# A change to a kernel

A Trainium2 kernel in Tile for eight cores. Each change is traced through the code before it is run; then its result is given, and at the end why.

## The inputs

From the reference program:

~~~python
kernel_name = 'mk_metaformer_d1_conv_nchw384_r4_7182b7'
~~~

The reference program's inputs, by name, type and shape, before any split over the cores:

~~~text
x: bfloat16 [32, 96, 56, 56]
L0_conv_Wf: bfloat16 [384, 96]
L0_conv_bf: bfloat16 [384]
L0_conv_Wv: bfloat16 [384, 96]
L0_conv_bv: bfloat16 [384]
L0_conv_Wp: bfloat16 [96, 384]
L0_conv_bp: bfloat16 [96]
L0_conv_sim_alpha: bfloat16 [1]
L0_conv_sim_beta: bfloat16 [1]
L0_ffn_W1: bfloat16 [384, 96]
L0_ffn_b1: bfloat16 [384]
L0_ffn_W2: bfloat16 [96, 384]
L0_ffn_b2: bfloat16 [96]
~~~

## The kernel

This version passes the check below.

~~~python
import ml_dtypes
import numpy as np
import concourse.bass as bass
import concourse.tile as tile
from concourse import mybir
from concourse.libnrt import PhysicalAddress, get_dma_mask_from_physical, logical_to_physical_core_id
BF = mybir.dt.bfloat16
F32 = mybir.dt.float32
F16 = mybir.dt.float16
I32 = mybir.dt.int32
I16 = mybir.dt.int16
AF = mybir.ActivationFunctionType
OP = mybir.AluOpType
X = mybir.AxisListType.X
NR = 8
NT = 1568
NQ = 784
TW = 112
GROUPS = list(range(8))
MAGIC = 0x5F3759DF
NTN = 8
B_AT = {6: [(0, 0.3)], 7: [(1, 0.3)], 8: [(2, 0.0), (3, 0.5)], 9: [(4, 0.0), (5, 0.5)], 10: [(6, 0.2), (7, 0.5)]}
C_AT = {8: [(0, 0.1)], 9: [(1, 0.1), (2, 0.4)], 10: [(3, 0.0), (4, 0.1), (5, 0.2)], 11: [(6, 0.0), (7, 0.5)]}
def input_shard_spec():
    return {"x": (None, None, "hbm", None)}
def _bf_table():
    cols = {}
    parts = []
    at = 0
    def put(name, arr):
        nonlocal at
        full = np.zeros((128, arr.shape[1]), np.float32)
        full[: arr.shape[0]] = arr
        cols[name] = (at, at + arr.shape[1])
        at += arr.shape[1]
        parts.append(full)
    put("ident", np.eye(128))
    pool = np.zeros((TW, 7, 16))
    for i in range(7):
        for k in range(TW):
            row, col = 4 * i + k // 28, k % 28
            pool[k, i, (row // 7) * 4 + col // 7] = 1.0
    put("pool", pool.reshape(TW, -1))
    head = np.zeros((128, 3, 8))
    for j in range(3):
        for p in range(128):
            head[p, j, (128 * j + p) // 48] = 1.0
    put("head", head.reshape(128, -1))
    sel = np.zeros((96, 255))
    sel[:, 127] = 1.0
    put("sel", sel)
    put("ones", np.ones((128, 128)))
    return np.concatenate(parts, 1).astype(ml_dtypes.bfloat16), cols
def _f32_table():
    ind1 = np.zeros((128, 76), np.float32)
    ind1[:76] = 1.0 / (76 * 96)
    ind2 = np.zeros((128, 96), np.float32)
    for o in range(95):
        for k in range(95):
            if o // 19 == k // 19:
                ind2[k, o] = 1.0 / (19 * 384)
    return np.concatenate([np.eye(128, dtype=np.float32), ind1, ind2, np.ones((128, 128), np.float32)], 1)
def _sel_table():
    t = np.zeros((8, NR, 2), np.float32)
    for p in range(8):
        for r in range(NR):
            img = 4 * r + p // 2
            g = img // 6
            lo = (4 * r) // 6
            if g < 5:
                t[p, r, g - lo] = 1.0
    return t.reshape(8, NR * 2)
def kernel(tc, ins, outs):
    nc = tc.nc
    out_d = outs[0]
    bft, bcol = _bf_table()
    cb_d = nc.inline_tensor(bft)
    cf_d = nc.inline_tensor(_f32_table())
    cs_d = nc.inline_tensor(_sel_table())
    one_d = nc.inline_tensor(np.ones((1, NT), ml_dtypes.bfloat16))
    scr = nc.dram_tensor("ln_scr", [2 * NR, 28, 56], BF, kind="Internal")
    recv = nc.dram_tensor("recv_buf", [NR, 8, 96, NT], BF, kind="Internal")
    pid_sp = nc.sync.partition_id()
    from contextlib import ExitStack
    with ExitStack() as es:
        es.enter_context(nc.allow_low_precision(reason="bf16 data"))
        es.enter_context(nc.allow_non_contiguous_dma(reason="small weights"))
        const = es.enter_context(tc.sbuf_pool(name="const", bufs=1))
        work = es.enter_context(tc.sbuf_pool(name="work", bufs=2))
        small = es.enter_context(tc.sbuf_pool(name="small", bufs=3))
        keep = es.enter_context(tc.sbuf_pool(name="keep", bufs=1))
        big = es.enter_context(tc.psum_pool(name="big", bufs=2))
        lps = es.enter_context(tc.psum_pool(name="lps", bufs=1))
        smp = es.enter_context(tc.psum_pool(name="smp", bufs=2))
        def bigt():
            return big.tile([128, 1024], F32, name="ps_big")
        def lt():
            return lps.tile([128, 1024], F32, name="ps_l")
        def trt():
            return smp.tile([128, 512], F32, name="ps_sm")[:].bitcast(BF)
        def smt():
            return smp.tile([128, 512], F32, name="ps_sm")
        cb = const.tile([128, bft.shape[1]], BF, name="cb")
        nc.sync.dma_start(out=cb[:], in_=cb_d[:, :])
        c = lambda n: cb[:, bcol[n][0]:bcol[n][1]]
        ident = c("ident")
        poolind = c("pool").rearrange("p (i m) -> p i m", m=16)
        headind = c("head").rearrange("p (j h) -> p j h", h=8)
        sel = c("sel")
        ones = c("ones")
        def load_x(r, after=None):
            xt = keep.tile([96, NT], BF, name=f"xt{r}")
            q = pid_sp // 2
            src = ins["x"][bass.ds(q + 4 * r, 1), :, :, :].rearrange("o c h w -> (o c) (h w)")
            if after is not None:
                nc.vector.tensor_copy(xt[0:1, 0:1], after[0:1, 0:1])
            nc.sync.dma_start(out=xt[:], in_=src)
            return xt
        xts = [None] * NR
        xts[0] = load_x(0)
        wf = const.tile([48, 8, 97], BF, name="wf")
        wv = const.tile([48, 8, 97], BF, name="wv")
        nc.sync.dma_start(out=wf[:, :, 0:96], in_=ins["L0_conv_Wf"][:, :].rearrange("(h p) c -> p h c", p=48))
        nc.scalar.dma_start(out=wf[:, :, 96], in_=ins["L0_conv_bf"][:].rearrange("(h p) -> p h", p=48))
        cf = const.tile([128, 128 + 76 + 96 + 128], F32, name="cf")
        nc.sync.dma_start(out=cf[:], in_=cf_d[:, :])
        identf, ind1, ind2, onesf = cf[:, 0:128], cf[:, 128:204], cf[:, 204:300], cf[:, 300:428]
        nc.sync.dma_start(out=wv[:, :, 0:96], in_=ins["L0_conv_Wv"][:, :].rearrange("(h p) c -> p h c", p=48))
        nc.scalar.dma_start(out=wv[:, :, 96], in_=ins["L0_conv_bv"][:].rearrange("(h p) -> p h", p=48))
        wp = const.tile([96, 384], BF, name="wp")
        nc.sync.dma_start(out=wp[:], in_=ins["L0_conv_Wp"][:, :])
        w1 = const.tile([76, 5, 96], BF, name="w1")
        nc.sync.dma_start(out=w1[:], in_=ins["L0_ffn_W1"][0:380, :].rearrange("(g p) c -> p g c", p=76))
        w2 = const.tile([96, 384], BF, name="w2")
        nc.sync.dma_start(out=w2[:], in_=ins["L0_ffn_W2"][:, :])
        W1T = const.tile([97, 384], BF, name="W1T")
        nc.scalar.dma_start(out=W1T[96:97, :], in_=ins["L0_ffn_b1"][:].unsqueeze(0))
        vec = const.tile([128, 4], BF, name="vec")
        nc.scalar.dma_start(out=vec[0:96, 0:1], in_=ins["L0_conv_bp"][:].unsqueeze(1))
        nc.scalar.dma_start(out=vec[0:96, 1:2], in_=ins["L0_ffn_b2"][:].unsqueeze(1))
        nc.scalar.dma_start(out=vec[:, 2:3], in_=ins["L0_conv_sim_alpha"][:].unsqueeze(0).to_broadcast([128, 1]))
        nc.scalar.dma_start(out=vec[:, 3:4], in_=ins["L0_conv_sim_beta"][:].unsqueeze(0).to_broadcast([128, 1]))
        selt = const.tile([128, NR * 2], F32, name="selt")
        nc.sync.dma_start(out=selt[:], in_=cs_d[bass.ds(pid_sp, 1), :].to_broadcast([128, NR * 2]))
        bp = const.tile([96, 1], F32, name="bp")
        nc.vector.tensor_copy(bp[:], vec[0:96, 0:1])
        b2 = const.tile([96, 1], F32, name="b2")
        nc.vector.tensor_copy(b2[:], vec[0:96, 1:2])
        alpha = const.tile([128, 1], F32, name="alpha")
        nc.vector.tensor_copy(alpha[:], vec[:, 2:3])
        hbeta = const.tile([128, 1], F32, name="hbeta")
        nc.vector.tensor_scalar(hbeta[:], vec[:, 3:4], 0.5, None, op0=OP.mult)
        NB = 2
        xnq = [const.tile([97, NT + 16], BF, name=f"xnq{i}") for i in range(NB)]
        xnT = [const.tile([112, 14 * 98 + 32], BF, name=f"xnT{i}") for i in range(NB)]
        sqb = [const.tile([128, 3, NT + 16], BF, name=f"sqb{i}") for i in range(1)]
        tnb = [const.tile([97, NT], BF, name=f"tnb{i}") for i in range(NTN)]
        bdb = [const.tile([97, 1032], BF, name=f"bdb{i}") for i in range(2)]
        pmb = [const.tile([128, 128], BF, name=f"pmb{i}") for i in range(2)]
        nc.gpsimd.memset(sqb[0][:, :, NT:], 0.0)
        for i in range(NB):
            nc.vector.memset(xnq[i][:, NT:], 0.0)
            nc.sync.dma_start(out=xnq[i][96:97, 0:NT], in_=one_d[:, :])
            nc.gpsimd.memset(xnT[i][:, 13 * 98:], 0.0)
            nc.gpsimd.memset(xnT[i][:, :].rearrange("p (a b) -> p a b", b=2)[:, 48:686:49, 1], 0.0)
        for i in range(2):
            nc.gpsimd.memset(bdb[i][:], 0.0)
            nc.gpsimd.memset(pmb[i][:, 96:], 0.0)
        for i in range(NTN):
            nc.sync.dma_start(out=tnb[i][96:97, :], in_=one_d[:, :])
        WfT = const.tile([97, 384], BF, name="WfT")
        Qm = const.tile([97, 8, 128], BF, name="Qm")
        MT = const.tile([97, 8, 97], BF, name="MT")
        W2T = const.tile([128, 3, 96], BF, name="W2T")
        def center(w, np_, ng, name):
            s = small.tile([np_, ng], F32, name=f"cs_{name}")
            nc.vector.tensor_reduce(s[:], w, axis=X, op=OP.add)
            nc.vector.tensor_scalar(s[:], s[:], -1.0 / 96, None, op0=OP.mult)
            nc.vector.tensor_tensor(w, w, s[:].unsqueeze(2).to_broadcast([np_, ng, 96]), op=OP.add)
        def prep_f():
            center(wf[:, :, 0:96], 48, 8, "wf")
            tr = trt()
            for h in range(8):
                nc.tensor.transpose(tr[0:97, h * 48:h * 48 + 48], wf[:, h, :], ident[0:48, 0:48])
            nc.scalar.copy(WfT[:], tr[0:97, 0:384])
            ps = bigt()
            for h in range(8):
                nc.tensor.matmul(ps[0:97, h * 128:h * 128 + 97], wf[:, h, :], wf[:, h, :], start=True, stop=True)
            nc.vector.memset(Qm[:, :, 97:], 0.0)
            nc.scalar.copy(Qm[:, :, 0:97], ps[0:97, :].rearrange("p (h c) -> p h c", h=8)[:, :, 0:97])
        def prep_v():
            center(wv[:, :, 0:96], 48, 8, "wv")
            tr = trt()
            for h in range(8):
                nc.tensor.transpose(tr[0:48, h * 96:h * 96 + 96], wp[:, h * 48:h * 48 + 48], ident[0:96, 0:96])
            wpT = const.tile([48, 8, 96], BF, name="wpT")
            nc.scalar.copy(wpT[:].rearrange("p h o -> p (h o)"), tr[0:48, 0:768])
            ps = bigt()
            for h in range(8):
                nc.tensor.matmul(ps[0:97, h * 128:h * 128 + 96], wv[:, h, :], wpT[:, h, :], start=True, stop=True)
            nc.gpsimd.memset(MT[:, :, 96:97], 0.0)
            nc.gpsimd.memset(MT[96:97, :, 96:97], 1.0)
            nc.scalar.copy(MT[:, :, 0:96], ps[0:97, :].rearrange("p (h c) -> p h c", h=8)[:, :, 0:96])
        def prep_ffn():
            rs1 = small.tile([76, 5], F32, name="rs1")
            nc.vector.tensor_reduce(rs1[:], w1[:], axis=X, op=OP.add)
            ps = smt()
            nc.tensor.matmul(ps[0:76, 0:5], ind1[0:76, :], rs1[:], start=True, stop=True)
            mn1 = small.tile([76, 5], F32, name="mn1")
            nc.vector.tensor_copy(mn1[:], ps[0:76, 0:5])
            z1 = work.tile([76, 5, 96], F32, name="z1", bufs=1)
            nc.vector.tensor_tensor(z1[:], w1[:], mn1[:].unsqueeze(2).to_broadcast([76, 5, 96]), op=OP.subtract)
            s1 = const.tile([76, 5, 96], BF, name="s1w")
            nc.scalar.activation(s1[:], z1[:], AF.Sign)
            center(s1[:], 76, 5, "w1")
            tr = trt()
            for g in range(5):
                nc.tensor.transpose(tr[0:96, g * 76:g * 76 + 76], s1[:, g, :], ident[0:76, 0:76])
            nc.scalar.copy(W1T[0:96, 0:380], tr[0:96, 0:380])
            nc.vector.memset(W1T[0:96, 380:384], 0.0)
            rs2 = small.tile([96, 1], F32, name="rs2")
            nc.vector.tensor_reduce(rs2[:], w2[:], axis=X, op=OP.add)
            ps = smt()
            nc.tensor.matmul(ps[0:96, 0:1], ind2[0:96, :], rs2[:], start=True, stop=True)
            mn2 = small.tile([96, 1], F32, name="mn2")
            nc.vector.tensor_scalar(mn2[:], ps[0:96, 0:1], -1.0, None, op0=OP.mult)
            s2 = const.tile([96, 384], BF, name="s2w")
            nc.scalar.activation(s2[:], w2[:], AF.Sign, bias=mn2[:])
            tr = trt()
            for j in range(3):
                nc.tensor.transpose(tr[:, j * 96:j * 96 + 96], s2[:, j * 128:j * 128 + 128], ident[0:96, 0:96])
            nc.scalar.copy(W2T[:].rearrange("p j o -> p (j o)"), tr[:, 0:288])
            nc.vector.memset(W2T[:, :, 95:96], 0.0)
        def rsqrt(v, shape, name, out=None):
            n = shape
            y = small.tile(n, F32, name=f"rq_y{name}")
            a = small.tile(n, F32, name=f"rq_a{name}")
            full = tuple(slice(None) for _ in n)
            vi, yi = v.bitcast(I32), y[full].bitcast(I32)
            nc.vector.tensor_scalar(yi, vi, 1, None, op0=OP.logical_shift_right)
            nc.vector.tensor_scalar(yi, yi, -1.0, float(MAGIC), op0=OP.mult, op1=OP.add)
            for it in range(2):
                nc.vector.tensor_tensor(a[full], y[full], y[full], op=OP.mult)
                nc.vector.scalar_tensor_tensor(a[full], a[full], -0.5, v, op0=OP.mult, op1=OP.mult)
                dst = y[full] if (it == 0 or out is None) else out
                nc.vector.scalar_tensor_tensor(dst, a[full], 1.5, y[full], op0=OP.add, op1=OP.mult)
            return y
        def ln_stats(srcs, slots, eps, eng, nm):
            n = 28 * len(srcs)
            sqs = []
            for src in srcs:
                sq = work.tile([96, NT], BF, name="lnsq")
                if eng is None:
                    nc.vector.tensor_tensor(sq[:, 0:1120], src[:, 0:1120], src[:, 0:1120], op=OP.mult)
                    nc.gpsimd.tensor_tensor(sq[:, 1120:], src[:, 1120:], src[:, 1120:], op=OP.mult)
                elif eng is nc.scalar:
                    nc.scalar.activation(sq[:], src, AF.Square)
                else:
                    eng.tensor_tensor(sq[:], src, src, op=OP.mult)
                sqs.append(sq[:])
            st = smt()
            for c0, group in ((56, sqs), (0, srcs)):
                for k, src in enumerate(group):
                    for j in range(28):
                        R = 28 * k + j
                        nc.tensor.matmul(st[:, c0:c0 + 56], sel[0:96, 127 - R:255 - R], src[:, j * 56:j * 56 + 56],
                                         start=R == 0, stop=R == n - 1)
            m2 = small.tile([n, 56], F32, name="m2")
            nc.scalar.activation(m2[:], st[0:n, 0:56], AF.Square, scale=1.0 / 96)
            v = small.tile([n, 56], F32, name="var")
            nc.vector.scalar_tensor_tensor(v[:], st[0:n, 56:112], 1.0 / 96, m2[:], op0=OP.mult, op1=OP.subtract)
            nc.vector.tensor_scalar(v[:], v[:], 0.0, eps, op0=OP.max, op1=OP.add)
            rb = small.tile([n, 56], BF, name="rbf")
            rsqrt(v[:], [n, 56], "ln", out=rb[:])
            for k, slot in enumerate(slots):
                nc.sync.dma_start(out=scr[slot, :, :], in_=rb[28 * k:28 * k + 28, :])
        def ln_load(slot, nm):
            bc = work.tile([96, NT], BF, name="lnbc" + nm, bufs=3 if nm == "a" else 2)
            nc.sync.dma_start(out=bc[:], in_=scr[slot, :, :].rearrange("a b -> (a b)").unsqueeze(0).to_broadcast([96, NT]))
            return bc
        def mm784(ps, M, lhsT, rhs, **kw):
            nc.tensor.matmul(ps[0:M, 0:512], lhsT, rhs[:, 0:512], **kw)
            nc.tensor.matmul(ps[0:M, 512:784], lhsT, rhs[:, 512:784], **kw)
        def local_max(pm, np_, name):
            m = small.tile([np_, 1], F32, name=f"lm_{name}")
            nc.vector.tensor_reduce(m[:], pm, axis=X, op=OP.max)
            ps = smt()
            nc.tensor.transpose(ps[0:1, 0:np_], m[:], identf[0:np_, 0:np_])
            o = keep.tile([1, 1], F32, name=f"lmo_{name}")
            nc.vector.tensor_reduce(o[:], ps[0:1, 0:np_], axis=X, op=OP.max)
            return o
        e1 = [keep.tile([1, 8, 1], F32, name=f"e1_{r}") for r in range(NR)]
        e2 = [keep.tile([1, 8, 1], F32, name=f"e2_{r}") for r in range(NR)]
        SG1 = keep.tile([128, 5], F32, name="SG1")
        SG2 = keep.tile([128, 5], F32, name="SG2")
        tts, y2s, hs = [None] * NR, [None] * NR, [None] * NR
        bc1, bc2, a1out, rns = [None] * NR, [None] * NR, [None] * NR, [None] * NR
        def stage_a0(rs, eng=nc.gpsimd):
            ln_stats([xts[r][:] for r in rs], [2 * r for r in rs], 1e-6, eng, "a")
        def stage_a1(r):
            xt = xts[r]
            bc = bc1[r]
            xq = xnq[r % NB]
            v = lambda a: a.rearrange("c (a q b) -> c q a b", q=2, b=28)
            for q in range(2):
                nc.vector.tensor_tensor(xq[0:96, q * NQ:(q + 1) * NQ].rearrange("c (a b) -> c a b", b=28),
                                        v(xt[:])[:, q], v(bc[:])[:, q], op=OP.mult)
            yield
            xT = xnT[r % NB]
            tr = bigt()[:].bitcast(BF)
            for i in range(14):
                o = (i // 7) * 1024 + (i % 7) * 98
                nc.tensor.transpose(tr[:, o:o + 97], xq[0:97, i * TW:i * TW + 128], ident[0:97, 0:97])
            nc.scalar.copy(xT[:, 0:14 * 98].rearrange("p (q i c) -> p q i c", q=2, c=98)[:, :, :, 0:97],
                           tr[0:112, :].rearrange("p (q f) -> p q f", q=2)[:, :, 0:686]
                           .rearrange("p q (i c) -> p q i c", c=98)[:, :, :, 0:97])
            yield
            ps = smt()
            for q in range(2):
                for i in range(7):
                    k = (7 * q + i) * 98
                    nc.tensor.matmul(ps[:, q * 16:q * 16 + 16], xT[:, k:k + 128], poolind[0:112, i, :],
                                     start=i == 0, stop=i == 6)
            xp = small.tile([97, 32], BF, name="xp")
            nc.scalar.activation(xp[:], ps[0:97, 0:32], AF.Copy, scale=1.0 / 49)
            yield
            ps = smt()
            for h in range(8):
                nc.tensor.matmul(ps[:, h * 32:h * 32 + 32], Qm[:, h, :], xp[:], start=True, stop=True)
            gs = small.tile([97, 8, 32], F32, name="gs")
            nc.scalar.copy(gs[:].rearrange("p h m -> p (h m)"), ps[0:97, 0:256])
            yield
            prod = small.tile([97, 32, 8], BF, name="prod")
            nc.vector.tensor_tensor(prod[:].rearrange("p m h -> p h m"), gs[:],
                                    xp[:].unsqueeze(1).to_broadcast([97, 8, 32]), op=OP.mult)
            ps = smt()
            for q in range(2):
                nc.tensor.matmul(ps[:, q:q + 1], prod[:, q * 16:q * 16 + 16, :].rearrange("p m h -> p (m h)"),
                                 ones[0:97, 0:1], start=True, stop=True)
            yield
            ssq = small.tile([128, 2], F32, name="ssq")
            nc.vector.tensor_scalar(ssq[:], ps[:, 0:2], 1e-24, None, op0=OP.max)
            rs = rsqrt(ssq[:], [128, 2], "g")
            yield
            D = small.tile([128, 2, 128], F32, name="D")
            for q in range(2):
                nc.vector.tensor_scalar(D[:, q, :], identf, rs[:, q:q + 1], alpha[:], op0=OP.mult, op1=OP.mult)
            ps = smt()
            nc.tensor.matmul(ps[:, 0:256], onesf, D[:].rearrange("p q k -> p (q k)"), start=True, stop=True)
            gt = small.tile([97, 32, 8], mybir.dt.float16, name="gt")
            nc.vector.tensor_tensor(gt[:], gs[:].rearrange("p h m -> p m h"),
                                    ps[0:97, 0:256].rearrange("p (m h) -> p m h", h=8), op=OP.mult)
            a1out[r] = (xp, gt)
            yield
        def stage_a1d(r):
            sq = sqb[0]
            xq = xnq[r % NB]
            for j in range(3):
                for s in range(2):
                    ps = bigt()
                    mm784(ps, 128, WfT[:, j * 128:(j + 1) * 128], xq[0:97, s * NQ:(s + 1) * NQ], start=True, stop=True)
                    nc.scalar.activation(sq[:, j, s * NQ:(s + 1) * NQ], ps[:, 0:784], AF.Square)
                    yield
            ps = smt()
            for i in range(14):
                for j in range(3):
                    nc.tensor.matmul(ps[:, i * 8:i * 8 + 8], sq[:, j, i * TW:i * TW + 128], headind[:, j, :],
                                     start=j == 0, stop=j == 2)
            nv = small.tile([112, 112], F32, name="nv")
            nc.vector.tensor_scalar(nv[:], ps[0:112, 0:112], 1e-24, None, op0=OP.max)
            rn = rsqrt(nv[:], [112, 112], "n")
            rns[r] = rn[:]
            yield
        def stage_a2(r):
            xp, gt = a1out[r]
            rn = rns[r]
            xq, xT, xt = xnq[r % NB], xnT[r % NB], xts[r]
            tt = tts[r] = xt
            mx = small.tile([112, 14, 8], F32, name="mx")
            mks = []
            for q in range(2):
                L = lt()
                for i in range(7):
                    k = (7 * q + i) * TW
                    nc.tensor.matmul(L[:, i * 128:i * 128 + 128], xq[0:97, k:k + 128],
                                     gt[:, q * 16:q * 16 + 16, :].rearrange("p m h -> p (m h)"), start=True, stop=True)
                Lv = L[0:112, 0:896].rearrange("p (i m h) -> p i m h", m=16, h=8)
                mq = mx[:, 7 * q:7 * q + 7, :]
                nc.vector.tensor_reduce(mq, Lv.rearrange("p i m h -> p i h m"), axis=X, op=OP.max)
                mk = work.tile([112, 7, 16, 8], BF, name="mk")
                nc.vector.tensor_tensor(mk[:], Lv, mq.unsqueeze(2).to_broadcast([112, 7, 16, 8]), op=OP.is_equal)
                mks.append(mk)
                yield
            co = small.tile([112, 112], F32, name="co")
            nc.vector.tensor_tensor(co[:], mx[:].rearrange("p i h -> p (i h)"), rn, op=OP.mult)
            th = small.tile([112, 112], F32, name="th")
            nc.scalar.activation(th[:], co[:], AF.Tanh, scale=0.5, bias=hbeta[0:112, :])
            sim = small.tile([112, 14, 8], BF, name="sim")
            nc.vector.tensor_scalar(sim[:].rearrange("p i h -> p (i h)"), th[:], 0.5, 0.5, op0=OP.mult, op1=OP.add)
            Ss = []
            for q in range(2):
                S = work.tile([112, 7, 16, 8], BF, name="S")
                nc.vector.tensor_tensor(
                    S[:], mks[q][:], sim[:, 7 * q:7 * q + 7, :].unsqueeze(2).to_broadcast([112, 7, 16, 8]), op=OP.mult)
                Ss.append(S[:].rearrange("p i m h -> p i (m h)"))
            yield
            v = lambda a: a.rearrange("c (a q b) -> c q a b", q=2, b=28)
            STs = []
            for q in range(2):
                Sf = Ss[q]
                ps = smt()
                for i in range(7):
                    k = (7 * q + i) * 98
                    nc.tensor.matmul(ps[:, 0:128], xT[:, k:k + 128], Sf[:, i, :], start=i == 0, stop=i == 6)
                bdv = bdb[q][:].rearrange("p (h k) -> p h k", k=129)[:, :, 0:128].rearrange("p h (m e) -> p h m e", e=8)[:, :, :, 0]
                nc.vector.tensor_tensor(bdv, ps[0:97, 0:128].rearrange("p (m h) -> p h m", h=8),
                                        xp[:, q * 16:q * 16 + 16].unsqueeze(1).to_broadcast([97, 8, 16]), op=OP.add)
                tr = lt()[:].bitcast(BF)
                for i in range(7):
                    nc.tensor.transpose(tr[:, i * TW:i * TW + TW], Sf[:, i, :], ident[0:112, 0:112])
                ST = work.tile([128, NQ], BF, name="ST")
                nc.scalar.copy(ST[:], tr[:, 0:NQ])
                STs.append(ST)
                yield
            for q in range(2):
                ST, bd = STs[q], bdb[q]
                ps = smt()
                for h in range(8):
                    nc.tensor.matmul(ps[:, 0:97], bd[:, h * 128:h * 128 + 128], MT[:, h, :], start=h == 0, stop=h == 7)
                ri = small.tile([128, 1], F32, name="ri")
                nc.vector.reciprocal(ri[:], ps[:, 96:97])
                pm = pmb[q]
                nc.scalar.activation(pm[:, 0:96], ps[:, 0:96], AF.Copy, scale=ri[:])
                ps = lt()
                xv = v(xt[:])[:, q]
                nc.tensor.matmul(ps[0:96, 0:512], pm[:, 0:96], ST[:, 0:512], start=True, stop=False)
                nc.tensor.matmul(ps[0:96, 0:504], ident[0:96, 0:96], xv[:, 0:18], start=False, stop=False)
                nc.tensor.matmul(ps[0:96, 504:512], ident[0:96, 0:96], xv[:, 18, 0:8], start=False, stop=True)
                nc.tensor.matmul(ps[0:96, 512:784], pm[:, 0:96], ST[:, 512:784], start=True, stop=False)
                nc.tensor.matmul(ps[0:96, 512:532], ident[0:96, 0:96], xv[:, 18, 8:28], start=False, stop=False)
                nc.tensor.matmul(ps[0:96, 532:784], ident[0:96, 0:96], xv[:, 19:28], start=False, stop=True)
                nc.scalar.activation(xv, ps[0:96, 0:784].rearrange("c (a b) -> c a b", b=28), AF.Identity, bias=bp[:])
                yield
        def stage_l2(r):
            ln_stats([tts[r][:]], [2 * r + 1], 1e-5, None, "b")
            bc2[r] = ln_load(2 * r + 1, "b")
        def stage_a3(r, cc):
            tt = tts[r]
            bc = bc2[r]
            tn = tnb[r % NTN]
            nc.gpsimd.tensor_tensor(tn[0:96, :], tt[:], bc[:], op=OP.mult)
            yield
            pm = small.tile([128, 6], F32, name="pm1")
            for s in range(2):
                for j in range(3):
                    ps = bigt()
                    mm784(ps, 128, W1T[:, j * 128:(j + 1) * 128], tn[:, s * NQ:(s + 1) * NQ], start=True, stop=True)
                    nc.vector.tensor_reduce(pm[:, 2 * j + s:2 * j + s + 1], ps[:, 0:784], axis=X, op=OP.max,
                                            apply_absolute_value=True)
                    yield
            o = local_max(pm[:], 128, f"a{r}")
            inc = cc.remote_dma_broadcast_einops(e1[r][:], o[:], remote_sem=cc.sems[r], repeat="R p f -> S p R f")
            cc.wait_inc(cc.sems[r], inc, acquire=[e1[r][:]])
            yield
        def group_scale(g, e, SG, name):
            pieces = []
            lo, hi = 12 * g, 12 * g + 12
            for r in range(NR):
                a, b = max(lo, 8 * r), min(hi, 8 * r + 8)
                if a < b:
                    pieces.append((r, a - 8 * r, b - 8 * r))
            t = small.tile([1, 4], F32, name=f"gm_{name}")
            for k, (r, a, b) in enumerate(pieces):
                nc.vector.tensor_reduce(t[:, k:k + 1], e[r][:, a:b, 0], axis=X, op=OP.max)
            gm = small.tile([1, 4], F32, name=f"gs_{name}")
            nc.vector.tensor_reduce(gm[:, 0:1], t[:, 0:len(pieces)], axis=X, op=OP.max)
            nc.vector.tensor_scalar(gm[:, 1:2], gm[:, 0:1], 1e-5, None, op0=OP.add)
            nc.vector.tensor_scalar(gm[:, 2:3], gm[:, 0:1], 1e-30, None, op0=OP.max)
            rc = small.tile([1, 2], F32, name=f"gr_{name}")
            nc.vector.reciprocal(rc[:], gm[:, 1:3])
            nc.vector.tensor_scalar(rc[:, 1:2], rc[:, 1:2], 128.0 - 1e-5, None, op0=OP.mult)
            sc = small.tile([1, 1], F32, name=f"gc_{name}")
            nc.vector.scalar_tensor_tensor(sc[:], rc[:, 0:1], 128.0, rc[:, 1:2], op0=OP.mult, op1=OP.min)
            ps = smt()
            nc.tensor.matmul(ps[:, 0:1], onesf[0:1, :], sc[:], start=True, stop=True)
            nc.vector.tensor_copy(SG[:, g:g + 1], ps[:, 0:1])
        def round_scale(r, SG, name):
            lo, hi = (4 * r) // 6, (4 * r + 3) // 6
            if lo == hi:
                return SG[:, lo:lo + 1]
            t = small.tile([128, 1], F32, name=f"rsc_{name}")
            nc.vector.tensor_scalar(t[:], SG[:, lo:lo + 1], selt[:, 2 * r:2 * r + 1], None, op0=OP.mult)
            if hi < 5:
                nc.vector.scalar_tensor_tensor(t[:], SG[:, hi:hi + 1], selt[:, 2 * r + 1:2 * r + 2], t[:],
                                               op0=OP.mult, op1=OP.add)
            return t[:]
        def stage_b(r, cc):
            s1 = round_scale(r, SG1, "b")
            tn = tnb[r % NTN]
            y2 = keep.tile([96, NT], BF, name=f"y2_{r}")
            y2s[r] = y2
            pm = small.tile([96, 2], F32, name="pm2")
            for s in range(2):
                hq = work.tile([128, 3, NQ], BF, name="hq")
                for j in range(3):
                    ps = bigt()
                    mm784(ps, 128, W1T[:, j * 128:(j + 1) * 128], tn[:, s * NQ:(s + 1) * NQ], start=True, stop=True)
                    nc.scalar.activation(hq[:, j, :], ps[:, 0:784], AF.Gelu, scale=s1)
                    yield
                ps = bigt()
                for j in range(3):
                    mm784(ps, 96, W2T[:, j, :], hq[:, j, :], start=j == 0, stop=j == 2)
                if r < 4:
                    nc.scalar.activation(y2[:, s * NQ:(s + 1) * NQ], ps[0:96, 0:784], AF.Identity, bias=b2[:])
                else:
                    nc.vector.tensor_scalar(y2[:, s * NQ:(s + 1) * NQ], ps[0:96, 0:784], b2[:], None, op0=OP.add)
                nc.vector.tensor_reduce(pm[:, s:s + 1], y2[:, s * NQ:(s + 1) * NQ], axis=X, op=OP.max,
                                        apply_absolute_value=True)
                yield
            o = local_max(pm[:], 96, f"b{r}")
            sem = cc.sems[NR + r]
            inc = cc.remote_dma_broadcast_einops(e2[r][:], o[:], remote_sem=sem, repeat="R p f -> S p R f")
            cc.wait_inc(sem, inc, acquire=[e2[r][:]])
            yield
        def stage_c(r, cc):
            s2 = round_scale(r, SG2, "c")
            ot = y2s[r]
            nc.vector.tensor_scalar(ot[:], y2s[r][:], s2[0:96], None, op0=OP.mult)
            (nc.gpsimd if r < 5 else nc.vector).tensor_tensor(ot[:], ot[:], tts[r][:], op=OP.add)
            sem = cc.sems[2 * NR + r]
            for arm in tc.SwitchCoreId([mybir.EngineType.Pool], n=128):
                rank = arm.logical % 8
                pa0 = None
                me = arm.pa
                root = PhysicalAddress.from_phys(logical_to_physical_core_id(arm.logical - rank), node_id=arm.node_id_4)
                if rank:
                    mask = get_dma_mask_from_physical(me.phys, root.phys)
                    cc.remote_dma(recv[r, rank, :, :], ot[:], remote_sem=sem, pid=root.pnc, routing_id=root.rid,
                                  dma_engine_mask=mask)
                else:
                    tot = 0
                    for k in range(1, 8):
                        ph = logical_to_physical_core_id(arm.logical + k)
                        tot += bin(get_dma_mask_from_physical(ph, me.phys)).count("1")
                    cc.wait_inc(sem, tot, acquire=[recv[r, :, :, :]])
            dst = out_d[4 * r, :, 0:28, :].rearrange("c h w -> c (h w)")
            nc.sync.dma_start(out=dst, in_=ot[:], cond=pid_sp == 0)
            for k in range(1, 8):
                img, half = 4 * r + k // 2, k % 2
                dst = out_d[img, :, 28 * half:28 * half + 28, :].rearrange("c h w -> c (h w)")
                nc.sync.dma_start(out=dst, in_=recv[r, k, :, :], cond=pid_sp == 0)
        with tc.collective(replica_groups=[GROUPS], sems=3 * NR,
                           shared_outs=[*[e[:] for e in e1], *[e[:] for e in e2], recv[:, :, :, :]]) as cc:
            def weave(gens):
                live = [[g[0], 0, g[1], g[2] if len(g) > 2 else 0.0] for g in gens]
                while live:
                    live.sort(key=lambda t: t[3] + (1 - t[3]) * t[1] / t[2])
                    t = live[0]
                    try:
                        next(t[0])
                        t[1] += 1
                    except StopIteration:
                        live.remove(t)
            def chain(*gs):
                for g in gs:
                    yield from g()
            scaled = set()
            def later_b(b):
                for g in sorted({(4 * b) // 6, min((4 * b + 3) // 6, 4)}):
                    if ("1", g) not in scaled:
                        scaled.add(("1", g))
                        group_scale(g, e1, SG1, "1")
                yield
                yield from stage_b(b, cc)
            def later_c(b):
                for g in sorted({(4 * b) // 6, min((4 * b + 3) // 6, 4)}):
                    if ("2", g) not in scaled:
                        scaled.add(("2", g))
                        group_scale(g, e2, SG2, "2")
                stage_c(b, cc)
                yield
            def sched(t):
                gens, dense = [], []
                if 0 <= t - 1 < NR:
                    gens.append((stage_a2(t - 1), 7))
                if 0 <= t < NR:
                    gens.append((stage_a1(t), 7))
                weave(gens)
                if 3 <= t + 1 < NR:
                    bc1[t + 1] = ln_load(2 * t + 2, "a")
                if 0 <= t - 1 < NR:
                    stage_l2(t - 1)
                if 0 <= t < NR:
                    dense.append((stage_a1d(t), 7))
                if 0 <= t - 2 < NR:
                    dense.append((stage_a3(t - 2, cc), 9, 0.6))
                for r, at in B_AT.get(t, []):
                    dense.append((later_b(r), 11, at))
                for r, at in C_AT.get(t, []):
                    dense.append((later_c(r), 1, at))
                weave(dense)
            stage_a0([0], nc.vector)
            bc1[0] = ln_load(0, "a")
            prep_f()
            for r in range(1, 4):
                xts[r] = load_x(r)
            stage_a0([1], nc.scalar)
            stage_a0([2, 3], nc.scalar)
            for r in range(1, 3):
                bc1[r] = ln_load(2 * r, "a")
            prep_v()
            for r in range(4, NR):
                xts[r] = load_x(r, bc1[0])
            for t in range(12):
                sched(t)
                if t == 0:
                    prep_ffn()
                if t == 1:
                    stage_a0([4, 5])
                if t == 2:
                    stage_a0([6, 7])
~~~

## The check

Each version is built for the chip and then run in the instruction-level simulator with its race detector on. The run must end, and the outputs must be finite and agree with the reference within bounds. A version can fail by a data race, a semaphore race, a deadlock, NaN or inf, wrong values, a read of memory that it has not written, or a refusal by the build. The simulator fills memory that was never written with NaN and refuses most reads of bytes that still belong to an earlier tile. Tile gives a tile its slot at its first write; tiles of one tag take their slots in the order in which the code first writes them, while other ready work may be reordered; a deadlock over slots is found when the kernel is built.

## Change 1, to the kernel above

~~~diff
--- before.py
+++ after.py
@@ -19,8 +19,9 @@
 GROUPS = list(range(8))
 MAGIC = 0x5F3759DF
 NTN = 8
-B_AT = {6: [(0, 0.3)], 7: [(1, 0.3)], 8: [(2, 0.0), (3, 0.5)], 9: [(4, 0.0), (5, 0.5)], 10: [(6, 0.2), (7, 0.5)]}
-C_AT = {8: [(0, 0.1)], 9: [(1, 0.1), (2, 0.4)], 10: [(3, 0.0), (4, 0.1), (5, 0.2)], 11: [(6, 0.0), (7, 0.5)]}
+B_AT = {6: [(0, 0.5)], 7: [(1, 0.5)], 8: [(2, 0.3)], 9: [(3, 0.0), (4, 0.3), (5, 0.6)], 10: [(6, 0.0), (7, 0.4)]}
+C_AT = {8: [(0, 0.1)], 9: [(1, 0.1), (2, 0.3)], 10: [(3, 0.1), (4, 0.3), (5, 0.5)], 11: [(6, 0.0), (7, 0.5)]}
+PEB = 7
 def input_shard_spec():
     return {"x": (None, None, "hbm", None)}
 def _bf_table():
@@ -78,6 +79,10 @@
     cf_d = nc.inline_tensor(_f32_table())
     cs_d = nc.inline_tensor(_sel_table())
     one_d = nc.inline_tensor(np.ones((1, NT), ml_dtypes.bfloat16))
+    rs_np = np.zeros((28, 28, 96), np.float32)
+    for j in range(28):
+        rs_np[j, j] = 1.0
+    rs_d = nc.inline_tensor(rs_np.reshape(28, -1).astype(ml_dtypes.bfloat16))
     scr = nc.dram_tensor("ln_scr", [2 * NR, 28, 56], BF, kind="Internal")
     recv = nc.dram_tensor("recv_buf", [NR, 8, 96, NT], BF, kind="Internal")
     pid_sp = nc.sync.partition_id()
@@ -150,6 +155,8 @@
         nc.vector.tensor_copy(alpha[:], vec[:, 2:3])
         hbeta = const.tile([128, 1], F32, name="hbeta")
         nc.vector.tensor_scalar(hbeta[:], vec[:, 3:4], 0.5, None, op0=OP.mult)
+        rowsel = const.tile([28, 28, 96], BF, name="rowsel")
+        nc.sync.dma_start(out=rowsel[:].rearrange("p a b -> p (a b)"), in_=rs_d[:, :])
         NB = 2
         xnq = [const.tile([97, NT + 16], BF, name=f"xnq{i}") for i in range(NB)]
         xnT = [const.tile([112, 14 * 98 + 32], BF, name=f"xnT{i}") for i in range(NB)]
@@ -272,6 +279,8 @@
             nc.vector.tensor_scalar(v[:], v[:], 0.0, eps, op0=OP.max, op1=OP.add)
             rb = small.tile([n, 56], BF, name="rbf")
             rsqrt(v[:], [n, 56], "ln", out=rb[:])
+            if not slots:
+                return rb
             for k, slot in enumerate(slots):
                 nc.sync.dma_start(out=scr[slot, :, :], in_=rb[28 * k:28 * k + 28, :])
         def ln_load(slot, nm):
@@ -303,7 +312,7 @@
             xq = xnq[r % NB]
             v = lambda a: a.rearrange("c (a q b) -> c q a b", q=2, b=28)
             for q in range(2):
-                nc.vector.tensor_tensor(xq[0:96, q * NQ:(q + 1) * NQ].rearrange("c (a b) -> c a b", b=28),
+                (nc.gpsimd if r >= 3 else nc.vector).tensor_tensor(xq[0:96, q * NQ:(q + 1) * NQ].rearrange("c (a b) -> c a b", b=28),
                                         v(xt[:])[:, q], v(bc[:])[:, q], op=OP.mult)
             yield
             xT = xnT[r % NB]
@@ -442,13 +451,26 @@
                 nc.scalar.activation(xv, ps[0:96, 0:784].rearrange("c (a b) -> c a b", b=28), AF.Identity, bias=bp[:])
                 yield
         def stage_l2(r):
+            if r >= PEB:
+                rb = ln_stats([tts[r][:]], [], 1e-5, nc.vector, "b")
+                tn = tnb[r % NTN]
+                for s in range(2):
+                    ps = bigt()
+                    for j in range(14):
+                        o = 56 * j if j < 9 else 512 + 56 * (j - 9)
+                        nc.tensor.matmul(ps[0:96, o:o + 56], rowsel[:, 14 * s + j, :], rb[:], start=True, stop=True)
+                    for lo, hi, o in ((0, 504, 0), (504, 784, 512)):
+                        nc.vector.tensor_tensor(tn[0:96, s * NQ + lo:s * NQ + hi], tts[r][:, s * NQ + lo:s * NQ + hi],
+                                                ps[0:96, o:o + hi - lo], op=OP.mult)
+                return
             ln_stats([tts[r][:]], [2 * r + 1], 1e-5, None, "b")
             bc2[r] = ln_load(2 * r + 1, "b")
         def stage_a3(r, cc):
             tt = tts[r]
             bc = bc2[r]
             tn = tnb[r % NTN]
-            nc.gpsimd.tensor_tensor(tn[0:96, :], tt[:], bc[:], op=OP.mult)
+            if r < PEB:
+                nc.gpsimd.tensor_tensor(tn[0:96, :], tt[:], bc[:], op=OP.mult)
             yield
             pm = small.tile([128, 6], F32, name="pm1")
             for s in range(2):
@@ -528,28 +550,30 @@
             nc.vector.tensor_scalar(ot[:], y2s[r][:], s2[0:96], None, op0=OP.mult)
             (nc.gpsimd if r < 5 else nc.vector).tensor_tensor(ot[:], ot[:], tts[r][:], op=OP.add)
             sem = cc.sems[2 * NR + r]
+            gather(r, cc, ot, sem, [k for k in range(1, 8) if r < NR - 1 or k < 4])
+            dst = out_d[4 * r, :, 0:28, :].rearrange("c h w -> c (h w)")
+            nc.sync.dma_start(out=dst, in_=ot[:], cond=pid_sp == 0)
+        def gather(r, cc, src, sem, ranks):
+            lo, hi = ranks[0], ranks[-1] + 1
             for arm in tc.SwitchCoreId([mybir.EngineType.Pool], n=128):
                 rank = arm.logical % 8
-                pa0 = None
                 me = arm.pa
                 root = PhysicalAddress.from_phys(logical_to_physical_core_id(arm.logical - rank), node_id=arm.node_id_4)
-                if rank:
+                if rank in ranks:
                     mask = get_dma_mask_from_physical(me.phys, root.phys)
-                    cc.remote_dma(recv[r, rank, :, :], ot[:], remote_sem=sem, pid=root.pnc, routing_id=root.rid,
+                    cc.remote_dma(recv[r, rank, :, :], src[:], remote_sem=sem, pid=root.pnc, routing_id=root.rid,
                                   dma_engine_mask=mask)
-                else:
+                elif rank == 0:
                     tot = 0
-                    for k in range(1, 8):
+                    for k in ranks:
                         ph = logical_to_physical_core_id(arm.logical + k)
                         tot += bin(get_dma_mask_from_physical(ph, me.phys)).count("1")
-                    cc.wait_inc(sem, tot, acquire=[recv[r, :, :, :]])
-            dst = out_d[4 * r, :, 0:28, :].rearrange("c h w -> c (h w)")
-            nc.sync.dma_start(out=dst, in_=ot[:], cond=pid_sp == 0)
-            for k in range(1, 8):
+                    cc.wait_inc(sem, tot, acquire=[recv[r, lo:hi, :, :]])
+            for k in ranks:
                 img, half = 4 * r + k // 2, k % 2
                 dst = out_d[img, :, 28 * half:28 * half + 28, :].rearrange("c h w -> c (h w)")
                 nc.sync.dma_start(out=dst, in_=recv[r, k, :, :], cond=pid_sp == 0)
-        with tc.collective(replica_groups=[GROUPS], sems=3 * NR,
+        with tc.collective(replica_groups=[GROUPS], sems=3 * NR + 1,
                            shared_outs=[*[e[:] for e in e1], *[e[:] for e in e2], recv[:, :, :, :]]) as cc:
             def weave(gens):
                 live = [[g[0], 0, g[1], g[2] if len(g) > 2 else 0.0] for g in gens]
@@ -588,17 +612,22 @@
                 weave(gens)
                 if 3 <= t + 1 < NR:
                     bc1[t + 1] = ln_load(2 * t + 2, "a")
-                if 0 <= t - 1 < NR:
+                if 0 <= t - 1 < NR - 1:
                     stage_l2(t - 1)
                 if 0 <= t < NR:
                     dense.append((stage_a1d(t), 7))
-                if 0 <= t - 2 < NR:
-                    dense.append((stage_a3(t - 2, cc), 9, 0.6))
+                if 0 <= t - 2 < NR - 1:
+                    dense.append((stage_a3(t - 2, cc), 9, 0.6 if t < NR else 0.0))
                 for r, at in B_AT.get(t, []):
                     dense.append((later_b(r), 11, at))
                 for r, at in C_AT.get(t, []):
                     dense.append((later_c(r), 1, at))
                 weave(dense)
+                if t == NR:
+                    stage_l2(t - 1)
+                    for _ in stage_a3(t - 1, cc):
+                        pass
+                    gather(NR - 1, cc, tts[NR - 1], cc.sems[3 * NR], [4, 5, 6, 7])
             stage_a0([0], nc.vector)
             bc1[0] = ln_load(0, "a")
             prep_f()
~~~

### Trace

1. The diff, in order.
- `B_AT`, `C_AT`, `PEB = 7`: new schedule. t=9 now lists three `later_b`: `(3, 0.0), (4, 0.3), (5, 0.6)`. This touches tags `hq` (work, bufs=2), `ps_big` (bufs=2), `ps_sm`.
- `rs_np`, `rs_d`, `rowsel`: a [28, 28, 96] bf16 constant.
- `ln_stats` returns `rb` when `slots` is empty.
- `stage_a1` multiplies on gpsimd for r>=3.
- `stage_l2(7)` broadcasts `rb` by PE into `ps_big` and writes `tnb[7]`; `stage_a3` skips its multiply there.
- `stage_c` calls the new `gather` with a list of ranks; semaphores become 25.
- `sched`: round 7's l2 and a3 move to the end of t=8, followed by an early `gather` of `tts[7]`.

2. `rowsel`: 28*96*2 = 5376 bytes a partition. The main tiles sum as follows: const about 69 KB, keep about 51 KB, work about 44 KB, small about 22 KB; near 186 KB before and 192 KB after. The Trainium skill's SBUF page gives about 208 KiB usable (212,992 bytes), so there is room. It is filled whole by one DMA before any matmul reads it.

3. `stage_l2(7)`: do the columns match? For s=0, j=0 gives o=0, j=8 gives o=448 (ends 504), j=9 gives o=512, j=13 gives o=736 (ends 792). No matmul crosses column 512. The reads `(0, 504, 0)` and `(504, 784, 512)` take 504 and 280 columns, and all of them were written. The one-hot row `14 * s + j` selects that row of `rb`, [28, 56], contraction 28. Each matmul has `start=True` and none accumulates; the skill's PSUM page says a start clears bits, not data, so earlier columns stand. The VectorE multiply has one PSUM input. Row 96 of `tnb[7]` still holds the ones from its DMA.

4. The gpsimd multiply reads `xt` and `bc` and writes `xq`, all in SBUF, so the operands are legal. `xnq[r % NB]` and its readers are the same tiles under the same names, so Tile's tracking covers the engine move.

5. Early gather: is `tts[7]` final, and is it the right data? `stage_a2(7)` runs in t=8's first weave; nothing later writes `xts[7]`. Ranks 4..7 hold images 28 + p//2 = 30, 31, group 5. `_sel_table` leaves zeros for g=5, and `round_scale(7)` has hi=5, so s2=0 there and `ot` would equal `tts[7]`. The values agree. `stage_c(7)` uses ranks 1..3 on `sems[23]`, the early call `sems[24]`, with acquires `recv[7, 1:4]` and `recv[7, 4:8]`. The recv slices are disjoint, and each semaphore's total counts only its own ranks.

6. Are the scales ready in code order? B(4) needs g=3, rounds 4 and 5; a3(5) is at t=7. B(6) needs g=4, rounds 6 and 7; a3(7) ends t=8. C(3) needs e2 of rounds 3, 4, issued at t=9, while C(3) is at t=10. C(4) needs round 5, also t=9. C(6) needs b(7), t=10, and is at t=11. Every `e` is acquired before its read.

7. t=9: how do three `stage_b` interleave? `later_b` yields once after the scales; then each half s makes j0, j1, j2, out. With n the steps done, the halves are n=1..4 and n=5..8. Keys: B3 = n/11, B4 = 0.3 + 0.7n/11, B5 = 0.6 + 0.4n/11.
- B3: j0 .091, j1 .182, j2 .273, out .364; second half j0 .455, j1 .545, j2 .636, out .727.
- B4: j0 .364, j1 .427, j2 .491, out .555; second half j0 .618, j1 .682, j2 .745, out .809.
- B5: j0 .636, j1 .673, j2 .709, out .745.
- C1 at .1 and C2 at .3 take no `hq` and no `ps_big`.

8. First trips on `hq`, in order of first write: 3a, 4a, 3b, 4b, 5a. 3a takes one slot at .091 and 4a the other near .364. 3a's last reader is B3's out at .364; it frees its slot for 3b at .455. 4a's last reader is B4's out at .555; it frees its slot for 4b at .618. So far two slots suffice.

9. The fifth, 5a, is first written by B5's j0 Gelu at .636. Its slot needs 3b or 4b released. 3b's last readers are the matmuls of B3's second out, .727; 4b's are B4's second out, .809. So 5a's first write must wait for a later piece of code. Could that later work be reordered past it? Ready work may move, so the question is whether B3's out can become ready.

10. That out needs a `ps_big` tile, and this tag is also first written in code order: B4 j0 (.618), B3 j2 and B5 j0 (tied at .636), B5 j1 (.673), B4 j1 (.682), B5 j2 (.709), B3 out (.727). B5 j0's matmul takes one slot; its reader `nc.scalar.activation(hq[:, j, :], ps[:, 0:784], AF.Gelu, scale=s1)` writes 5a and is blocked. B3 j2's reader writes 3b, which has a slot, so that PSUM slot frees. B5 j1 takes it, and its reader also writes 5a, hence is blocked. Both `ps_big` slots are now held.

11. B4 j1 is next for the tag and finds no slot, so B5 j2 and B3 out cannot be written either. 3b is not released without B3 out, and 4b not without B4 j1, j2 and out. The cycle: 5a waits for 3b's release, that waits for B3's out, that waits for a `ps_big` slot, and those slots wait for writes into 5a. The tie at .636 changes nothing, because B5 j1 at .673 precedes both B4 j1 and B3 out in either order.

12. Was this reachable before? The old tables put at most two `later_b` in one t, each with one unfinished `hq`, so two slots covered them.

13. Weighing: layout, scales, gather ranks and semaphore totals held. The three-way weave at t=9 over-commits `hq` and both `ps_big` slots on every schedule that keeps tag order. The expected end is a slot deadlock found when the kernel is built, before any values exist.

Verdict before the run: it deadlocks (chance of passing: 5 in 100).

### Result

The version deadlocked.

~~~text
concourse.bass_interp.DeadlockException: Deadlock detected!
Tile hq_4741 (needed by I-4745, InstActivation from kernel.py::530) is waiting for a slot of tag 'hq' (without tag= or offset=, a tile's tag is its name) of pool 'work' (bufs=2); all of that tag's slots are held by hq_4712, hq_4734.
Tile ps_big_4754 (needed by I-4755, InstMatmult from kernel.py::291) is waiting for a slot of tag 'ps_big' (without tag= or offset=, a tile's tag is its name) of pool 'big' (bufs=2); all of that tag's slots are held by ps_big_4742, ps_big_4750.
If the tiles on a line above must be live at the same time, raise bufs= for their tag or give some of them another tag.
Core 0, ins I-4756, InstMatmult from kernel.py::292 deadlocked waiting for instruction I-4755, InstMatmult from kernel.py::291 to start in instruction I-4756
Core 0, ins I-4757, InstActivation from kernel.py::530 deadlocked waiting for instruction I-4756, InstMatmult from kernel.py::292 to complete in instruction I-4757
Core 0, ins I-4757, InstActivation from kernel.py::530 deadlocked waiting for instruction I-4755, InstMatmult from kernel.py::291 to complete in instruction I-4757
Core 0, ins I-4759, InstMatmult from kernel.py::291 deadlocked waiting for instruction I-4755, InstMatmult from kernel.py::291 to start in instruction I-4759
Core 0, ins I-4760, InstMatmult from kernel.py::292 deadlocked waiting for instruction I-4755, InstMatmult from kernel.py::291 to start in instruction I-4760
Core 0, ins I-4761, InstActivation from kernel.py::530 deadlocked waiting for instruction I-4760, InstMatmult from kernel.py::292 to complete in instruction I-4761
Core 0, ins I-4761, InstActivation from kernel.py::530 deadlocked waiting for instruction I-4759, InstMatmult from kernel.py::291 to complete in instruction I-4761
Core 0, ins I-4763, InstMatmult from kernel.py::291 deadlocked waiting for instruction I-4759, InstMa
~~~

## Trying a fix

Steps 8 to 11 found this fault. Likely `hq_4741` is 5a, held off by 3b and 4b (`hq_4712`, `hq_4734`); `ps_big_4742` and `ps_big_4750` feed it, and `ps_big_4754` is B4 j1. A repair can supply a third `hq` slot; that keeps the new `B_AT`.

~~~diff
--- before.py
+++ after.py
@@ -524,5 +524,5 @@
             pm = small.tile([96, 2], F32, name="pm2")
             for s in range(2):
-                hq = work.tile([128, 3, NQ], BF, name="hq")
+                hq = work.tile([128, 3, NQ], BF, name="hq", bufs=3)
                 for j in range(3):
                     ps = bigt()
~~~

With three slots 5a joins 3b and 4b, since 4a ends at .555. The second half of B5 starts at .782, after 3b ends at .727 and 5a at .745, so three slots cover t=9; t=10 has only two `later_b`. `pm2` has three slots too. The extra slot costs 4704 bytes, near 197 KB of 208. The risk left is a second fault in the untested early `gather` or the 25th semaphore. Chance of passing: 86 in 100.

The patched version passed the check.

The run confirms that three `hq` slots break the cycle, and it bears out the forecast. The patch cures the fault, though the patched version was not run on a chip. It adds no order and keeps the change whole, for 4704 bytes a partition. The t=9 entry of `B_AT` is another place: a start of 0.75 for round 5 would put 5a after B3's last output by the same keys, at the price of overlap; no run tested that.

## Why change 1 failed

The rule that decides the case comes from the checker's text: a tile gets its slot at its first write, and tiles of one tag are first written in code order. A tile that waits for a slot therefore holds back every later first write of its tag. Here 5a of `hq` waits for 3b or 4b, and both stay live until outputs whose `ps_big` tiles come later in that tag's order. The two `ps_big` slots are held by tiles whose readers must write 5a. Before the change no entry of `B_AT` held more than two `later_b`, each with at most one unfinished `hq`, so `bufs=2` was enough.

On a chip. The build stops while the instructions are being ordered, so no program exists and nothing reaches a chip.

The trace in hindsight. The forecast before the first run was right. Steps 9 to 11 decided it, and their keys hold on a recount: B3 at n=7 gives 7/11 = .636, B5 at n=1 gives .6 + .4/11 = .636, and B4 at n=6 gives .3 + 4.2/11 = .682.

The failing build settled nothing about the other parts of the change, such as the `rowsel` broadcast and the split `gather`. The patched version leaves them alone and passed with them.

To carry over. When a schedule table lets one more copy of a generator interleave, count its unfinished tiles of each tag against `bufs`. Then see whether the release of each tile that holds a slot needs a first write that is itself held back, either behind the waiting tile in its tag's order or by slots of another tag that the blocked copy holds.
